# A change to a kernel

A Trainium2 kernel in Tile for eight cores. Each change is traced through the code before it is run; then its result is given, and at the end why.

## The inputs

From the reference program:

~~~python
kernel_name = 'mk_adaln_ffn_d1_seqx_r4_2280d0'
~~~

The reference program's inputs, by name, type and shape, before any split over the cores:

~~~text
x: bfloat16 [64, 64, 512]
cond_2048: bfloat16 [64, 512]
L0_cond_coupling: bfloat16 [512, 512]
L0_cond_bias: bfloat16 [512]
L0_ffn_gate_w: bfloat16 [8, 512]
L0_ffn_gate_bias: bfloat16 [8]
L0_ffn_shared_gw: bfloat16 [1408, 512]
L0_ffn_shared_dw: bfloat16 [512, 704]
L0_ffn_up_w: bfloat16 [8, 704, 512]
L0_ffn_down_w: bfloat16 [8, 512, 352]
~~~

## The kernel

This version passes the check below.

~~~python
import numpy as np
import concourse.bass as bass
from concourse import mybir
from concourse.masks import make_identity
F32 = mybir.dt.float32
BF = mybir.dt.bfloat16
U32 = mybir.dt.uint32
AF = mybir.ActivationFunctionType
OP = mybir.AluOpType
ET = mybir.EngineType
H, EPS, ALPHA, BETA, CL = 0.01, 0.08, 0.7, 0.8, 20.0
SHIFT = ALPHA / BETA
T = 64
GROUPS = [16, 16, 16, 12, 4]
ALL = [list(range(8))]
CS = [H / 2, H / 2, H, H / 6]
def linear_forms():
    e = np.eye(6)
    d, p, q, q2, q3, q4 = e
    a1, a2 = H / 2 * EPS, H * EPS
    p2 = p + a1 * (q - BETA * p)
    p3 = p + a1 * (q2 - BETA * p2)
    p4 = p + a2 * (q3 - BETA * p3)
    g1 = H / 2 * (d - p)
    d2 = q + H / 2 * (d - p2)
    d3 = q + H * (d - p3)
    en = (q2 + 2 * q3 - q) / 3 + H / 6 * (d - p4)
    pn = (p2 + 2 * p3 + p4 - p) / 3 + a2 / 6 * (q4 - BETA * p4)
    return np.stack([g1, d2, d3, en, pn])
LF = linear_forms()
KU = [-c / 3 for c in CS]
KV = [CS[0] + 1.0, CS[1], CS[2], CS[3] + 1.0 / 3]
def input_shard_spec():
    c = ("core_a", "core_b", "hbm")
    return {"x": (c, None, None), "cond_2048": (c, None)}
class Tasks:
    def __init__(self):
        self.q = {"pe": [], "act": [], "dve": [], "pool": []}
        self.now = 0
    def add(self, eng, cost, fn, deps=()):
        t = {"cost": cost, "fn": fn, "deps": list(deps), "at": None}
        self.q[eng].append(t)
        return t
    def run(self, eng, budget):
        Q = self.q[eng]
        while Q and Q[0]["cost"] <= budget and all(d["at"] is not None and d["at"] < self.now for d in Q[0]["deps"]):
            t = Q.pop(0)
            t["fn"]()
            t["at"] = self.now
            budget -= t["cost"]
    def flush(self):
        while any(self.q.values()):
            self.now += 1
            for e in ("pe", "act", "dve", "pool"):
                self.run(e, 2000)
def kernel(tc, ins, outs):
    nc = tc.nc
    V, S, G, PE = nc.vector, nc.scalar, nc.gpsimd, nc.tensor
    x, cond, out = ins["x"], ins["cond_2048"], outs[0]
    with tc.sbuf_pool(name="const", bufs=1) as cp, tc.sbuf_pool(name="wk", bufs=3) as wk, \
         tc.sbuf_pool(name="fw", bufs=4) as fw, tc.sbuf_pool(name="grp", bufs=2) as gp, \
         tc.psum_pool(name="ps", bufs=1) as pp, tc.psum_pool(name="gu", bufs=3) as pgu, \
         tc.psum_pool(name="acc", bufs=1) as pacc, tc.psum_pool(name="misc", bufs=1) as pm:
        CT = cp.tile([128, 4, 512], BF, name="CT")
        nc.sync.dma_start_transpose(out=CT[:], in_=ins["L0_cond_coupling"][:, :])
        XT = cp.tile([128, 4, 512], BF, name="XT")
        nc.sync.dma_start_transpose(out=XT[:], in_=x[:, :, :].rearrange("b t n -> (b t) n"))
        cb = cp.tile([8, 512], BF, name="cb")
        nc.scalar.dma_start(out=cb[:], in_=cond[:, :])
        bb = cp.tile([4, 128], BF, name="bb")
        nc.scalar.dma_start(out=bb[:], in_=ins["L0_cond_bias"].rearrange("(a b) -> a b", b=128))
        gwb = cp.tile([8, 512], BF, name="gwb")
        nc.scalar.dma_start(out=gwb[:], in_=ins["L0_ffn_gate_w"][:, :])
        gbias = cp.tile([128, 8], BF, name="gbias")
        nc.gpsimd.dma_start(out=gbias[:], in_=ins["L0_ffn_gate_bias"].rearrange("(o e) -> o e", o=1).to_broadcast([128, 8]))
        SGT = cp.tile([128, 4, 1408], BF, name="SGT")
        nc.sync.dma_start_transpose(out=SGT[:], in_=ins["L0_ffn_shared_gw"][:, :])
        SDT = cp.tile([128, 6, 512], BF, name="SDT")
        for j in range(5):
            nc.sync.dma_start_transpose(out=SDT[:, j:j + 1, :], in_=ins["L0_ffn_shared_dw"][:, j * 128:j * 128 + 128])
        UPT = [cp.tile([128, 4, 704], BF, name=f"UPT{e}") for e in range(8)]
        DNT = [cp.tile([128, 3, 512], BF, name=f"DNT{e}") for e in range(8)]
        for e in range(8):
            nc.sync.dma_start_transpose(out=UPT[e][:], in_=ins["L0_ffn_up_w"][e, :, :])
            for j in range(2):
                nc.sync.dma_start_transpose(out=DNT[e][:, j:j + 1, :], in_=ins["L0_ffn_down_w"][e, :, j * 128:j * 128 + 128])
        identf = cp.tile([128, 128], F32, name="identf")
        make_identity(nc, identf[:])
        identb = cp.tile([128, 128], BF, name="identb")
        V.tensor_copy(identb[:], identf[:])
        rag = cp.tile([128, 8, 4, 96], BF, name="rag")
        for e in range(8):
            nc.scalar.dma_start(out=rag[:, e, :, :], in_=ins["L0_ffn_down_w"][e, :, 256:352].rearrange("(a p) h -> p a h", p=128))
        rags = cp.tile([128, 4, 64], BF, name="rags")
        nc.scalar.dma_start(out=rags[:], in_=ins["L0_ffn_shared_dw"][:, 640:704].rearrange("(a p) h -> p a h", p=128))
        cbf = cp.tile([8, 512], F32, name="cbf")
        V.tensor_copy(cbf[:], cb[:])
        bbf = cp.tile([4, 128], F32, name="bbf")
        V.tensor_copy(bbf[:], bb[:])
        gwf = cp.tile([8, 512], F32, name="gwf")
        V.tensor_copy(gwf[:], gwb[:])
        gbf = cp.tile([128, 8], F32, name="gbf")
        V.tensor_copy(gbf[:], gbias[:])
        mps = pm.tile([128, 512], F32, name="mps")
        for k in range(4):
            PE.transpose(mps[:, k * 8:k * 8 + 8], cbf[:, k * 128:(k + 1) * 128], identf[:8, :8])
        PE.transpose(mps[:, 32:36], bbf[:, :], identf[:4, :4])
        for k in range(4):
            PE.transpose(mps[:, 64 + k * 8:72 + k * 8], gwf[:, k * 128:(k + 1) * 128], identf[:8, :8])
        qraw0 = cp.tile([128, 4, 8], F32, name="qraw0")
        V.tensor_copy(qraw0[:], mps[:, 0:32].rearrange("p (a b) -> p a b", a=4))
        p0 = cp.tile([128, 32], F32, name="p0")
        V.tensor_scalar(p0[:], mps[:, 0:32], -SHIFT, None, OP.add)
        biasS = cp.tile([128, 4], F32, name="biasS")
        V.tensor_scalar(biasS[:], mps[:, 32:36], -SHIFT, None, OP.add)
        GWT = cp.tile([128, 4, 8], F32, name="GWT")
        V.tensor_copy(GWT[:], mps[:, 64:96].rearrange("p (a b) -> p a b", a=4))
        Q3 = [cp.tile([128, 4, 8, 4], F32, name=f"Q3_{i}") for i in range(6)]
        for t_ in Q3:
            V.memset(t_[:], 0.0)
        DL = [cp.tile([128, 4, 32, 4], F32, name=f"DL{i}") for i in range(2)]
        for t_ in DL:
            G.memset(t_[:], 0.0)
            for s in range(4):
                G.memset(t_[:, s, :, 0:1], KU[s])
                G.memset(t_[:, s, :, 2:3], KV[s])
        DD = cp.tile([128, T, 4, 32], F32, name="DD")
        for s in range(4):
            for k in range(4):
                eng = (V, G)[k % 2]
                eng.tensor_scalar(DD[:, :, s, k * 8:k * 8 + 8].rearrange("p t b -> p b t"), XT[:, k, :].rearrange("p (b t) -> p b t", t=T),
                                  biasS[:, k:k + 1], float(LF[s, 0]), OP.add, OP.mult)
        iota8i = cp.tile([128, 8], mybir.dt.int32, name="iota8i")
        G.iota(iota8i[:], pattern=[[1, 8]], base=0, channel_multiplier=0)
        iota8 = cp.tile([128, 8], F32, name="iota8")
        V.tensor_copy(iota8[:], iota8i[:])
        every_out = out[:, :, :].rearrange("(r b) t n -> t b r n", b=8)
        TK = Tasks()
        def weight_tasks():
            for e in range(9):
                psr = {}
                w = 96 if e < 8 else 64
                def tr(e=e, psr=psr, w=w):
                    psr["t"] = pm.tile([128, 512], BF, name="mps")
                    for a in range(4):
                        src = rag[:, e, a, :] if e < 8 else rags[:, a, :]
                        PE.transpose(psr["t"][:w, a * 128:(a + 1) * 128], src, identb[:])
                def ev(lo, e=e, psr=psr, w=w):
                    dst = DNT[e][:w, 2, lo:lo + 256] if e < 8 else SDT[:w, 5, lo:lo + 256]
                    S.activation(dst, psr["t"][:w, lo:lo + 256], AF.Copy)
                a_ = TK.add("pe", 250, tr, [prev_ev] if e else [])
                TK.add("act", 310, lambda f=ev: f(0), [a_])
                prev_ev = TK.add("act", 310, lambda f=ev: f(256), [a_])
            return prev_ev
        def ffn(t0, ts, QF):
            n = ts * 8
            L = {}
            xn = gp.tile([128, 512], BF, name="xn")
            for i in range(ts):
                nc.sync.dma_start(out=xn[i * 8:i * 8 + 8, :], in_=x[:, t0 + i, :])
            QB = gp.tile([128, 4, 128], BF, name="QB")
            for c in range(2):
                tqb = TK.add("act", 310, lambda c=c: S.activation(QB[:, 2 * c:2 * c + 2, :n], QF[:, 2 * c:2 * c + 2, :n], AF.Copy))
            def tl(nm, shape, dt=F32):
                L[nm] = gp.tile(shape, dt, name=nm)
                return L[nm]
            def gate():
                L["lg"] = pm.tile([128, 512], F32, name="mps")
                for k in range(4):
                    PE.matmul(L["lg"][:n, 0:8], QF[:, k, :n], GWT[:, k, :], start=(k == 0), stop=(k == 3))
            def gact():
                S.activation(tl("lt", [128, 8])[:n], L["lg"][:n, 0:8], AF.Tanh, scale=0.5)
                S.activation(tl("ls", [128, 8])[:n], L["lg"][:n, 0:8], AF.Silu)
                S.activation(tl("lg_", [128, 8])[:n], L["lg"][:n, 0:8], AF.Copy)
            steps = [
                ("pool", lambda: G.tensor_scalar(tl("lm", [128, 8])[:n], L["lg_"][:n], -1.0, 0.0, OP.min, OP.add)),
                ("pool", lambda: G.tensor_scalar(tl("mk", [128, 8])[:n], L["lg_"][:n], -1.0, 0.0, OP.is_lt, OP.add)),
                ("pool", lambda: G.tensor_scalar(tl("s1", [128, 8])[:n], L["lt"][:n], 0.5, 0.5, OP.mult, OP.add)),
                ("dve", lambda: V.reciprocal(tl("lr", [128, 8])[:n], L["lm"][:n])),
                ("pool", lambda: G.tensor_tensor(tl("s2", [128, 8])[:n], L["ls"][:n], L["lr"][:n], OP.mult)),
                ("pool", lambda: G.tensor_tensor(tl("s3", [128, 8])[:n], L["s2"][:n], L["s1"][:n], OP.subtract)),
                ("pool", lambda: G.tensor_tensor(tl("s4", [128, 8])[:n], L["s3"][:n], L["mk"][:n], OP.mult)),
                ("pool", lambda: G.tensor_tensor(tl("sc", [128, 8])[:n], L["s4"][:n], L["s1"][:n], OP.add)),
                ("pool", lambda: G.tensor_tensor(tl("sb", [128, 8])[:n], L["sc"][:n], gbf[:n], OP.add)),
                ("dve", lambda: V.max(tl("mx", [128, 8])[:n], L["sb"][:n])),
                ("dve", lambda: V.max_index(tl("mi", [128, 8], U32)[:n], L["mx"][:n], L["sb"][:n])),
                ("dve", lambda: V.tensor_copy(tl("mif", [128, 2])[:n], L["mi"][:n, 0:2])),
                ("dve", lambda: V.scalar_tensor_tensor(tl("o1", [128, 8])[:n], iota8[:n], L["mif"][:n, 0:1], L["sc"][:n], OP.is_equal, OP.mult)),
                ("dve", lambda: V.scalar_tensor_tensor(tl("o2", [128, 8])[:n], iota8[:n], L["mif"][:n, 1:2], L["sc"][:n], OP.is_equal, OP.mult)),
                ("pool", lambda: G.tensor_tensor(tl("ws", [128, 8])[:n], L["o1"][:n], L["o2"][:n], OP.add)),
                ("dve", lambda: V.reduce_sum(tl("wsum", [128, 1])[:n], L["ws"][:n], axis=mybir.AxisListType.X)),
                ("dve", lambda: V.reciprocal(tl("wr", [128, 1])[:n], L["wsum"][:n])),
                ("dve", lambda: V.tensor_scalar(tl("we", [128, 8], BF)[:n], L["ws"][:n], L["wr"][:n, 0:1], None, OP.mult)),
            ]
            tg0 = TK.add("pe", 400, gate, [tqb] + ([self_prev["misc"]] if self_prev["misc"] else []))
            tga = TK.add("act", 300, gact, [tg0])
            prev, peng = tga, "act"
            for eng, f in steps:
                t_ = TK.add(eng, 75 if eng == "dve" else 150, f, [prev] if eng != peng else [])
                prev, peng = t_, eng
            tl("WE", [128, 8, 128], BF)
            tcp = prev
            for hf in range(2):
                def wmm(hf=hf):
                    L["wps"] = pm.tile([128, 512], F32, name="mps")
                    for e in range(4):
                        ee = hf * 4 + e
                        PE.matmul(L["wps"][:, e * 128:e * 128 + n], L["we"][:n, ee:ee + 1].to_broadcast([n, 128]), identb[:n, :n], start=True, stop=True)
                tm_ = TK.add("pe", 220, wmm, [tcp])
                for e2 in range(2):
                    def wcp(hf=hf, e2=e2):
                        S.activation(L["WE"][:, hf * 4 + e2 * 2:hf * 4 + e2 * 2 + 2, :n],
                                     L["wps"][:].rearrange("p (a b) -> p a b", a=4)[:, e2 * 2:e2 * 2 + 2, :n], AF.Copy)
                    tcp = TK.add("act", 310, wcp, [tm_])
            self_prev["misc"] = tcp
            tWE = tcp
            jobs = []
            for j in range(6):
                w = 128 if j < 5 else 64
                jobs.append((SGT, 704 + j * 128, j * 128, w, SDT[:w, j, :], None))
            for e in range(8):
                for j in range(3):
                    w = 128 if j < 2 else 96
                    jobs.append((UPT[e], j * 128, 352 + j * 128, w, DNT[e][:w, j, :], e))
            nj = len(jobs)
            st = [dict() for _ in jobs]
            dn_t = []
            def down_task(i, W, w, dn, e):
                def down():
                    if i == 0:
                        L["acc"] = pacc.tile([128, 512], F32, name="acc")
                    if i == 0:
                        PE.matmul(L["acc"][:n, :], identb[:n, :n], xn[:n, :], start=True, stop=False)
                    PE.matmul(L["acc"][:n, :], st[i]["h"][:w, :n], dn, start=False, stop=(i == nj - 1))
                deps = [st[i]["th"]]
                if i == 0 and self_prev["acc"]:
                    deps.append(self_prev["acc"])
                st[i]["td"] = TK.add("pe", 264, down, deps)
            LAG = 3
            for i, (W, go, uo, w, dn, e) in enumerate(jobs):
                d0 = [tqb]
                hist = self_prev["h"]
                if len(hist) >= 3:
                    d0.append(hist[-3])
                def mmp(hf, k0, i=i, W=W, os=(go, uo), w=w):
                    if hf == 0 and k0 == 0:
                        st[i]["gu"] = pgu.tile([128, 2, 128], F32, name="gu")
                    o = os[hf]
                    for k in range(k0, k0 + 2):
                        PE.matmul(st[i]["gu"][:w, hf, :n], W[:, k, o:o + w], QB[:, k, :n], start=(k == 0), stop=(k == 3))
                for hf in range(2):
                    for k0 in (0, 2):
                        t2 = TK.add("pe", 132, lambda hf=hf, k0=k0, f=mmp: f(hf, k0), d0)
                def act(i=i, w=w):
                    st[i]["sg"] = fw.tile([128, 128], BF, name="sg")
                    S.activation(st[i]["sg"][:w, :n], st[i]["gu"][:w, 0, :n], AF.Silu)
                t3 = TK.add("act", 160, act, [t2])
                half = [(0, n)] if n <= 64 else [(0, 64), (64, n)]
                def hmul(lo, hi, i=i, w=w):
                    if lo == 0:
                        st[i]["h"] = fw.tile([128, 128], BF, name="h")
                    V.tensor_tensor(st[i]["h"][:w, lo:hi], st[i]["sg"][:w, lo:hi], st[i]["gu"][:w, 1, lo:hi], OP.mult)
                for lo, hi in half:
                    t4 = TK.add("dve", 135, lambda lo=lo, hi=hi, f=hmul: f(lo, hi), [t3])
                self_prev["h"].append(t4)
                st[i]["th"] = t4
                if e is not None:
                    def wmul(i=i, w=w, e=e):
                        h2 = fw.tile([128, 128], BF, name="h2")
                        G.tensor_tensor(h2[:w, :n], st[i]["h"][:w, :n], L["WE"][:w, e, :n], OP.mult)
                        st[i]["h"] = h2
                    st[i]["th"] = TK.add("pool", 383, wmul, [t4, tWE])
                if i >= LAG:
                    down_task(i - LAG, *[jobs[i - LAG][a] for a in (0, 3, 4, 5)])
            for i in range(nj - LAG, nj):
                down_task(i, *[jobs[i][a] for a in (0, 3, 4, 5)])
            last = st[nj - 1]["td"]
            res = tl("res", [128, 512], BF)
            for c in range(2):
                lastd = TK.add("act", 270, lambda c=c: S.activation(res[:n, c * 256:(c + 1) * 256], L["acc"][:n, c * 256:(c + 1) * 256], AF.Copy), [last])
            self_prev["acc"] = lastd
            def send():
                every = gp.tile([128, 8, 512], BF, name="every")
                with tc.collective(replica_groups=ALL, shared_outs=[every[:n]], sems=1) as cc:
                    (recv,) = cc.sems
                    inc = cc.remote_dma_broadcast_einops(every[:n], res[:n], remote_sem=recv, repeat="R p f -> S p R f")
                    cc.wait_inc(recv, inc, acquire=[every[:n]])
                for i in range(ts):
                    nc.sync.dma_start(out=every_out[t0 + i], in_=every[i * 8:i * 8 + 8, :, :])
            TK.add("pool", 300, send, [lastd])
        self_prev = {"misc": None, "acc": None, "h": []}
        CH = [(0, 1), (1, 2), (2, 4)]
        with tc.manual_schedule(engines={ET.PE, ET.Activation, ET.DVE, ET.Pool}):
            self_prev["misc"] = weight_tasks()
            q3 = Q3[0]
            for c in range(3):
                V.tensor_copy(q3[:, :, :, c + 1], qraw0[:])
            qi = 1
            par = 0
            D = DL[0]
            def sc(nm, src, c):
                t_ = wk.tile([128, 32], F32, name=nm)
                S.activation(t_[:], src, AF.Copy, scale=float(c))
                return t_
            def add(nm, a, b):
                t_ = wk.tile([128, 32], F32, name=nm)
                G.tensor_tensor(t_[:], a, b, OP.add)
                return t_
            def vec(q3_):
                return q3_[:, :, :, 1].rearrange("p a b -> p (a b)")
            def gam1(D, t, p):
                V.scalar_tensor_tensor(D[:, 0, :, 3], p[:], float(LF[0, 1]), DD[:, t, 0, :], OP.mult, OP.add)
            p = p0
            gam1(D, 0, p)
            g2 = add("gm2", sc("g2", p[:], LF[1, 1])[:], DD[:, 0, 1, :])
            thsrc = qraw0
            t0 = 0
            first = True
            for ts in GROUPS:
                QF = gp.tile([128, 4, 128], F32, name="QF", bufs=3)
                for t in range(t0, t0 + ts):
                    for s in range(4):
                        TK.now += 1
                        th = []
                        for lo, hi in CH:
                            th_ = wk.tile([128, hi - lo, 8], BF, name=f"th{lo}")
                            src = thsrc[:, lo:hi, :] if s == 0 else q3[:, lo:hi, :, 1]
                            S.activation(th_[:], src, AF.Tanh)
                            th += [th_[:, i, :] for i in range(hi - lo)]
                        qv = vec(q3)
                        if s == 0:
                            if t > 0:
                                S.activation(QFp[:, :, qcol:qcol + 8], q3[:, :, :, 1], AF.Copy)
                            g3 = sc("g3", p[:], LF[2, 1])
                            g4 = sc("g4", p[:], LF[3, 1])
                            aq = sc("aq", qv, LF[3, 2])
                        elif s == 1:
                            x1 = sc("x1", qv, LF[2, 3])
                            x2 = sc("x2", qv, LF[3, 3])
                            pc = sc("pc", p[:], LF[4, 1])
                            cq = sc("cq", vec(qbase), LF[4, 2])
                        elif s == 2:
                            y1 = sc("y1", qv, LF[3, 4])
                            y2 = sc("y2", qv, LF[4, 4])
                            x3 = sc("x3", vec(q3prev), LF[4, 3])
                        TK.run("act", (170, 170, 310, 310)[s])
                        if s == 3:
                            pacc_ = wk.tile([128, 32], F32, name="pac")
                            V.scalar_tensor_tensor(pacc_[:], qv, float(LF[4, 5]), P2[:], OP.mult, OP.add)
                        As = wk.tile([128, 4, 8, 4], F32, name="As")
                        Af, qf = (a.rearrange("p a b c -> p (a b c)") for a in (As[:], q3[:]))
                        dfl = D[:, s, :, :].rearrange("p a b -> p (a b)")
                        if s == 0:
                            V.tensor_tensor_scan(Af[:, 0:64], qf[:, 0:64], dfl[:, 0:64], 0.0, OP.mult, OP.add)
                            V.tensor_tensor_scan(Af[:, 64:128], qf[:, 64:128], dfl[:, 64:128], 0.0, OP.mult, OP.add)
                            V.scalar_tensor_tensor(D[:, 1, :, 3], qv, float(LF[1, 2]), g2[:], OP.mult, OP.add)
                        else:
                            V.tensor_tensor_scan(Af[:], qf[:], dfl[:], 0.0, OP.mult, OP.add)
                            if s < 3:
                                TK.run("dve", 170)
                        if s == 0:
                            t3 = add("t3", add("gm3", g3[:], DD[:, t, 2, :])[:], qv)
                            e0 = add("e0", add("gm4", g4[:], DD[:, t, 3, :])[:], aq[:])
                            qbase = q3
                        elif s == 1:
                            G.tensor_tensor(D[:, 2, :, 3], t3[:], x1[:], OP.add)
                            e1 = add("e1", e0[:], x2[:])
                            P0 = add("P0", pc[:], cq[:])
                        elif s == 2:
                            G.tensor_tensor(D[:, 3, :, 3], e1[:], y1[:], OP.add)
                            P2 = add("P2", add("P1", P0[:], x3[:])[:], y2[:])
                        else:
                            pn = wk.tile([128, 32], F32, name="pn")
                            G.tensor_scalar(pn[:], pacc_[:], CL - SHIFT, -CL - SHIFT, OP.min, OP.max)
                            p = pn
                            if t + 1 < T:
                                Dn = DL[(t + 1) % 2]
                                gam1(Dn, t + 1, p)
                                g2 = add("gm2", sc("g2", p[:], LF[1, 1])[:], DD[:, t + 1, 1, :])
                        q3prev = q3
                        if s:
                            TK.run("pool", 390)
                        icw = [pp.tile([128, 4, hi - lo, 8], F32, name=f"ic{lo}") for lo, hi in CH]
                        ic = [a[:, 0, :, :] for a in icw]
                        def dst(m):
                            return icw[m][:, :, 0, :] if m < 2 else icw[2][:, :, m - 2, :]
                        def mm(m, k):
                            PE.matmul(dst(m), CT[:, k, m * 128:(m + 1) * 128], th[k].unsqueeze(1).to_broadcast([128, 4, 8]), start=(k == 0 and m != 3), stop=(k == 3), skip_group_check=True)
                        for k in range(2):
                            for m in range(4):
                                mm(m, k)
                        for m in range(4):
                            for k in (2, 3):
                                mm(m, k)
                        TK.run("pe", 490)
                        if s < 3:
                            qn = Q3[qi % 6]
                            qi += 1
                            for i, (lo, hi) in enumerate(CH):
                                w = (hi - lo) * 8
                                icf = ic[i].rearrange("p a b -> p (a b)")
                                V.scalar_tensor_tensor(qn[:, lo:hi, :, 1:4].rearrange("p a b c -> p (a b) c"),
                                                       icf.unsqueeze(2).to_broadcast([128, w, 3]), CS[s],
                                                       As[:, lo:hi, :, 3].rearrange("p a b -> p (a b)").unsqueeze(2).to_broadcast([128, w, 3]), OP.mult, OP.add)
                            q3 = qn
                        else:
                            qraw = wk.tile([128, 4, 8], F32, name="qraw")
                            for i, (lo, hi) in enumerate(CH):
                                V.scalar_tensor_tensor(qraw[:, lo:hi, :], ic[i], CS[s], As[:, lo:hi, :, 3], OP.mult, OP.add)
                            qn = Q3[qi % 6]
                            qi += 1
                            for lo, hi in ((0, 2), (2, 4)):
                                V.tensor_scalar(qn[:, lo:hi, :, 1:4].rearrange("p a b c -> p (a b) c"),
                                                qraw[:, lo:hi, :].rearrange("p a b -> p (a b)").unsqueeze(2).to_broadcast([128, 16, 3]), CL, -CL, OP.min, OP.max)
                            q3 = qn
                            thsrc = qraw
                            QFp, qcol = QF, (t - t0) * 8
                            if t + 1 < T:
                                D = Dn
                        TK.run("dve", 140)
                if t == T - 1:
                    S.activation(QFp[:, :, qcol:qcol + 8], q3[:, :, :, 1], AF.Copy)
                TK.now += 1
                print("TASKS", t0, {k: (len(v), sum(a["cost"] for a in v)) for k, v in TK.q.items()}, flush=True)
                pend = (t0, ts, QF)
                t0 += ts
                if t == T - 1:
                    ffn(*pend)
                else:
                    ffn(*pend)
            TK.flush()
~~~

## The check

Each version is built for the chip and then run in the instruction-level simulator with its race detector on. The run must end, and the outputs must be finite and agree with the reference within bounds. A version can fail by a data race, a semaphore race, a deadlock, NaN or inf, wrong values, a read of memory that it has not written, or a refusal by the build. The simulator fills memory that was never written with NaN and refuses most reads of bytes that still belong to an earlier tile. Tile gives a tile its slot at its first write; tiles of one tag take their slots in the order in which the code first writes them, while other ready work may be reordered; a deadlock over slots is found when the kernel is built.

## Change 1, to the kernel above

~~~diff
--- before.py
+++ after.py
@@ -37,17 +37,24 @@
     def __init__(self):
         self.q = {"pe": [], "act": [], "dve": [], "pool": []}
         self.now = 0
-    def add(self, eng, cost, fn, deps=()):
-        t = {"cost": cost, "fn": fn, "deps": list(deps), "at": None}
+    def add(self, eng, cost, fn, deps=(), after=()):
+        t = {"cost": cost, "fn": fn, "deps": list(deps), "after": list(after), "at": None}
         self.q[eng].append(t)
         return t
+    def ready(self, t):
+        return all(d["at"] is not None and d["at"] < self.now for d in t["deps"]) and all(d["at"] is not None for d in t["after"])
     def run(self, eng, budget):
         Q = self.q[eng]
-        while Q and Q[0]["cost"] <= budget and all(d["at"] is not None and d["at"] < self.now for d in Q[0]["deps"]):
-            t = Q.pop(0)
-            t["fn"]()
-            t["at"] = self.now
-            budget -= t["cost"]
+        i = 0
+        while i < min(len(Q), 12):
+            if Q[i]["cost"] <= budget and self.ready(Q[i]):
+                t = Q.pop(i)
+                t["fn"]()
+                t["at"] = self.now
+                budget -= t["cost"]
+                i = 0
+            else:
+                i += 1
     def flush(self):
         while any(self.q.values()):
             self.now += 1
@@ -194,26 +201,6 @@
             ]
             tg0 = TK.add("pe", 400, gate, [tqb] + ([self_prev["misc"]] if self_prev["misc"] else []))
             tga = TK.add("act", 300, gact, [tg0])
-            prev, peng = tga, "act"
-            for eng, f in steps:
-                t_ = TK.add(eng, 75 if eng == "dve" else 150, f, [prev] if eng != peng else [])
-                prev, peng = t_, eng
-            tl("WE", [128, 8, 128], BF)
-            tcp = prev
-            for hf in range(2):
-                def wmm(hf=hf):
-                    L["wps"] = pm.tile([128, 512], F32, name="mps")
-                    for e in range(4):
-                        ee = hf * 4 + e
-                        PE.matmul(L["wps"][:, e * 128:e * 128 + n], L["we"][:n, ee:ee + 1].to_broadcast([n, 128]), identb[:n, :n], start=True, stop=True)
-                tm_ = TK.add("pe", 220, wmm, [tcp])
-                for e2 in range(2):
-                    def wcp(hf=hf, e2=e2):
-                        S.activation(L["WE"][:, hf * 4 + e2 * 2:hf * 4 + e2 * 2 + 2, :n],
-                                     L["wps"][:].rearrange("p (a b) -> p a b", a=4)[:, e2 * 2:e2 * 2 + 2, :n], AF.Copy)
-                    tcp = TK.add("act", 310, wcp, [tm_])
-            self_prev["misc"] = tcp
-            tWE = tcp
             jobs = []
             for j in range(6):
                 w = 128 if j < 5 else 64
@@ -235,9 +222,33 @@
                 deps = [st[i]["th"]]
                 if i == 0 and self_prev["acc"]:
                     deps.append(self_prev["acc"])
-                st[i]["td"] = TK.add("pe", 264, down, deps)
+                st[i]["td"] = TK.add("pe", 264, down, deps, [st[i - 1]["td"]] if i else [])
+            rt = {}
+            def routing():
+                prev, peng = tga, "act"
+                for eng, f in steps:
+                    t_ = TK.add(eng, 75 if eng == "dve" else 150, f, [prev] if eng != peng else [], [prev] if eng == peng else [])
+                    prev, peng = t_, eng
+                tl("WE", [128, 8, 128], BF)
+                tcp = prev
+                for hf in range(2):
+                    def wmm(hf=hf):
+                        L["wps"] = pm.tile([128, 512], F32, name="mps")
+                        for e in range(4):
+                            ee = hf * 4 + e
+                            PE.matmul(L["wps"][:, e * 128:e * 128 + n], L["we"][:n, ee:ee + 1].to_broadcast([n, 128]), identb[:n, :n], start=True, stop=True)
+                    tm_ = TK.add("pe", 220, wmm, [tcp])
+                    for e2 in range(2):
+                        def wcp(hf=hf, e2=e2):
+                            S.activation(L["WE"][:, hf * 4 + e2 * 2:hf * 4 + e2 * 2 + 2, :n],
+                                         L["wps"][:].rearrange("p (a b) -> p a b", a=4)[:, e2 * 2:e2 * 2 + 2, :n], AF.Copy)
+                        tcp = TK.add("act", 310, wcp, [tm_])
+                self_prev["misc"] = tcp
+                rt["tWE"] = tcp
             LAG = 3
             for i, (W, go, uo, w, dn, e) in enumerate(jobs):
+                if i == 2:
+                    routing()
                 d0 = [tqb]
                 hist = self_prev["h"]
                 if len(hist) >= 3:
@@ -248,20 +259,21 @@
                     o = os[hf]
                     for k in range(k0, k0 + 2):
                         PE.matmul(st[i]["gu"][:w, hf, :n], W[:, k, o:o + w], QB[:, k, :n], start=(k == 0), stop=(k == 3))
+                t2 = None
                 for hf in range(2):
                     for k0 in (0, 2):
-                        t2 = TK.add("pe", 132, lambda hf=hf, k0=k0, f=mmp: f(hf, k0), d0)
+                        t2 = TK.add("pe", 132, lambda hf=hf, k0=k0, f=mmp: f(hf, k0), d0, [t2] if t2 else ([self_prev["gu"]] if self_prev["gu"] else []))
+                self_prev["gu"] = t2
                 def act(i=i, w=w):
                     st[i]["sg"] = fw.tile([128, 128], BF, name="sg")
                     S.activation(st[i]["sg"][:w, :n], st[i]["gu"][:w, 0, :n], AF.Silu)
                 t3 = TK.add("act", 160, act, [t2])
-                half = [(0, n)] if n <= 64 else [(0, 64), (64, n)]
                 def hmul(lo, hi, i=i, w=w):
                     if lo == 0:
                         st[i]["h"] = fw.tile([128, 128], BF, name="h")
                     V.tensor_tensor(st[i]["h"][:w, lo:hi], st[i]["sg"][:w, lo:hi], st[i]["gu"][:w, 1, lo:hi], OP.mult)
-                for lo, hi in half:
-                    t4 = TK.add("dve", 135, lambda lo=lo, hi=hi, f=hmul: f(lo, hi), [t3])
+                hs, h2s = self_prev["hc"], self_prev["h2c"]
+                t4 = TK.add("dve", 200, lambda f=hmul: f(0, n), [t3], [hs[-4]()] if len(hs) >= 4 else [])
                 self_prev["h"].append(t4)
                 st[i]["th"] = t4
                 if e is not None:
@@ -269,7 +281,11 @@
                         h2 = fw.tile([128, 128], BF, name="h2")
                         G.tensor_tensor(h2[:w, :n], st[i]["h"][:w, :n], L["WE"][:w, e, :n], OP.mult)
                         st[i]["h"] = h2
-                    st[i]["th"] = TK.add("pool", 383, wmul, [t4, tWE])
+                    st[i]["th"] = tw = TK.add("pool", 383, wmul, [t4, rt["tWE"]], [h2s[-4]()] if len(h2s) >= 4 else [])
+                    h2s.append(lambda i=i: st[i]["td"])
+                    hs.append(lambda tw=tw: tw)
+                else:
+                    hs.append(lambda i=i: st[i]["td"])
                 if i >= LAG:
                     down_task(i - LAG, *[jobs[i - LAG][a] for a in (0, 3, 4, 5)])
             for i in range(nj - LAG, nj):
@@ -288,7 +304,7 @@
                 for i in range(ts):
                     nc.sync.dma_start(out=every_out[t0 + i], in_=every[i * 8:i * 8 + 8, :, :])
             TK.add("pool", 300, send, [lastd])
-        self_prev = {"misc": None, "acc": None, "h": []}
+        self_prev = {"misc": None, "acc": None, "h": [], "gu": None, "hc": [], "h2c": []}
         CH = [(0, 1), (1, 2), (2, 4)]
         with tc.manual_schedule(engines={ET.PE, ET.Activation, ET.DVE, ET.Pool}):
             self_prev["misc"] = weight_tasks()
@@ -311,8 +327,6 @@
             def gam1(D, t, p):
                 V.scalar_tensor_tensor(D[:, 0, :, 3], p[:], float(LF[0, 1]), DD[:, t, 0, :], OP.mult, OP.add)
             p = p0
-            gam1(D, 0, p)
-            g2 = add("gm2", sc("g2", p[:], LF[1, 1])[:], DD[:, 0, 1, :])
             thsrc = qraw0
             t0 = 0
             first = True
@@ -331,55 +345,51 @@
                         if s == 0:
                             if t > 0:
                                 S.activation(QFp[:, :, qcol:qcol + 8], q3[:, :, :, 1], AF.Copy)
+                            g2 = sc("g2", p[:], LF[1, 1])
                             g3 = sc("g3", p[:], LF[2, 1])
-                            g4 = sc("g4", p[:], LF[3, 1])
-                            aq = sc("aq", qv, LF[3, 2])
+                            cq = sc("cq", qv, LF[4, 2])
                         elif s == 1:
                             x1 = sc("x1", qv, LF[2, 3])
-                            x2 = sc("x2", qv, LF[3, 3])
+                            aq = sc("aq", vec(qbase), LF[3, 2])
+                            g4 = sc("g4", p[:], LF[3, 1])
                             pc = sc("pc", p[:], LF[4, 1])
-                            cq = sc("cq", vec(qbase), LF[4, 2])
                         elif s == 2:
+                            x2 = sc("x2", vec(q3prev), LF[3, 3])
                             y1 = sc("y1", qv, LF[3, 4])
+                            x3 = sc("x3", vec(q3prev), LF[4, 3])
                             y2 = sc("y2", qv, LF[4, 4])
-                            x3 = sc("x3", vec(q3prev), LF[4, 3])
-                        TK.run("act", (170, 170, 310, 310)[s])
+                        TK.run("act", (170, 170, 170, 550)[s])
+                        if s == 0:
+                            gam1(D, t, p)
+                        elif s == 1:
+                            V.scalar_tensor_tensor(D[:, 1, :, 3], vec(qbase), float(LF[1, 2]), gm2[:], OP.mult, OP.add)
+                        As = wk.tile([128, 4, 8, 4], F32, name="As")
+                        Af, qf = (a.rearrange("p a b c -> p (a b c)") for a in (As[:], q3[:]))
+                        dfl = D[:, s, :, :].rearrange("p a b -> p (a b)")
+                        for lo in (0, 64):
+                            V.tensor_tensor_scan(Af[:, lo:lo + 64], qf[:, lo:lo + 64], dfl[:, lo:lo + 64], 0.0, OP.mult, OP.add)
                         if s == 3:
                             pacc_ = wk.tile([128, 32], F32, name="pac")
                             V.scalar_tensor_tensor(pacc_[:], qv, float(LF[4, 5]), P2[:], OP.mult, OP.add)
-                        As = wk.tile([128, 4, 8, 4], F32, name="As")
-                        Af, qf = (a.rearrange("p a b c -> p (a b c)") for a in (As[:], q3[:]))
-                        dfl = D[:, s, :, :].rearrange("p a b -> p (a b)")
+                        TK.run("dve", (0, 205, 205, 205)[s])
                         if s == 0:
-                            V.tensor_tensor_scan(Af[:, 0:64], qf[:, 0:64], dfl[:, 0:64], 0.0, OP.mult, OP.add)
-                            V.tensor_tensor_scan(Af[:, 64:128], qf[:, 64:128], dfl[:, 64:128], 0.0, OP.mult, OP.add)
-                            V.scalar_tensor_tensor(D[:, 1, :, 3], qv, float(LF[1, 2]), g2[:], OP.mult, OP.add)
-                        else:
-                            V.tensor_tensor_scan(Af[:], qf[:], dfl[:], 0.0, OP.mult, OP.add)
-                            if s < 3:
-                                TK.run("dve", 170)
-                        if s == 0:
+                            gm2 = add("gm2", g2[:], DD[:, t, 1, :])
                             t3 = add("t3", add("gm3", g3[:], DD[:, t, 2, :])[:], qv)
-                            e0 = add("e0", add("gm4", g4[:], DD[:, t, 3, :])[:], aq[:])
                             qbase = q3
                         elif s == 1:
                             G.tensor_tensor(D[:, 2, :, 3], t3[:], x1[:], OP.add)
-                            e1 = add("e1", e0[:], x2[:])
+                            e0 = add("e0", add("gm4", g4[:], DD[:, t, 3, :])[:], aq[:])
                             P0 = add("P0", pc[:], cq[:])
                         elif s == 2:
+                            e1 = add("e1", e0[:], x2[:])
                             G.tensor_tensor(D[:, 3, :, 3], e1[:], y1[:], OP.add)
                             P2 = add("P2", add("P1", P0[:], x3[:])[:], y2[:])
                         else:
                             pn = wk.tile([128, 32], F32, name="pn")
                             G.tensor_scalar(pn[:], pacc_[:], CL - SHIFT, -CL - SHIFT, OP.min, OP.max)
                             p = pn
-                            if t + 1 < T:
-                                Dn = DL[(t + 1) % 2]
-                                gam1(Dn, t + 1, p)
-                                g2 = add("gm2", sc("g2", p[:], LF[1, 1])[:], DD[:, t + 1, 1, :])
                         q3prev = q3
-                        if s:
-                            TK.run("pool", 390)
+                        TK.run("pool", (390, 0, 160, 550)[s])
                         icw = [pp.tile([128, 4, hi - lo, 8], F32, name=f"ic{lo}") for lo, hi in CH]
                         ic = [a[:, 0, :, :] for a in icw]
                         def dst(m):
@@ -415,9 +425,7 @@
                             q3 = qn
                             thsrc = qraw
                             QFp, qcol = QF, (t - t0) * 8
-                            if t + 1 < T:
-                                D = Dn
-                        TK.run("dve", 140)
+                            D = DL[(t + 1) % 2]
                 if t == T - 1:
                     S.activation(QFp[:, :, qcol:qcol + 8], q3[:, :, :, 1], AF.Copy)
                 TK.now += 1
~~~

### Trace

1. Diff in order.
- `Tasks`: `add` gains `after`. `run` scans the first 12 tasks instead of only the head.
- The routing tasks move into `routing()`, called at `i == 2`. They touch PSUM tag `mps` (1 buffer) and SBUF `WE`.
- `down` gains an `after` chain, on PSUM tag `acc`.
- The `gu` matmuls gain a chain through `self_prev["gu"]`.
- `hmul` becomes one task over `(0, n)` at cost 200, with an `after` from `hs[-4]`. `wmul` gets one from `h2s[-4]`. These touch `h`, `h2` and `sg` (4 buffers each).
- Main chain: `gam1` and the write of `D[:, 1, :, 3]` move, and `g2`, `gm2`, `aq`, `g4`, `cq`, `x2`, `e0`, `e1` move between sub-steps. Every scan is split in two. The budgets change.
- The final `D = Dn` becomes `D = DL[(t + 1) % 2]`.

2. Main chain, s = 0. `g2 = sc("g2", p[:], LF[1, 1])` precedes `gm2 = add("gm2", g2[:], DD[:, t, 1, :])`. `gam1(D, t, p)` writes column 3 of `D[:, 0]` before the scan reads it. At t = 0, D is `DL[0]` and p is `p0`. At t = 1, D is `DL[1]`, whose other columns were set by the memsets. At t = 63 the rebinding to `DL[0]` is never used. All values are defined before use.

3. s = 1. `D[:, 1, :, 3]` takes `vec(qbase)` and `gm2`. `qbase = q3` was set in s = 0, so this is the same q as the old `qv`. `aq` also uses `qbase`. `g4` and `pc` use p, which is rebound only in s = 3. `P0` adds the s = 0 `cq` to `pc`.

4. s = 2 and s = 3. `x2` and `x3` read `vec(q3prev)`, the q3 of s = 1, where `x2` formerly read `qv`. `e1` adds `e0` and `x2` before `D[:, 3, :, 3]` is written. `P2` is formed in s = 2 and read by `pac` in s = 3. The Q3 ring has six entries and the oldest read is one sub-step back. Each `wk` tag is written once per t (`As` and the th tags four times) with three buffers, and its readers come before the reuse in code. The sums are the same, so the values do not change.

5. Split scans. Does cutting at 64 alter the recurrence? Every fourth element of `q3` (column 0) is zero, which restarts the product, and 64 is a multiple of 4. Initial value 0.0 is therefore equivalent, and s = 0 was already split this way.

6. Can the window break accumulation in `gu`? Each of the four tasks has the previous one as `after`, so the order is hf0/k0, hf0/k2, hf1/k0, hf1/k2. The Trainium skill states that a starting matmul clears the written-bits of the whole bank × quadrants; hf1 starts only once hf0 is complete, so hf0's data stay. `acc` starts only at `i == 0`, and every later `down` follows `td(i-1)`.

7. `gu` slots (3). `d0` holds `hist[-3]`, which is hmul(i-3) with a strictly earlier `at`. That is the last reader of the reused slot.

8. `mps`, one slot. Order: the `tr`/`ev` pairs, then gate, gact, wmm0, two wcp, wmm1, two wcp. The gate waits on `self_prev["misc"]`, the previous last wcp. wmm0 follows the last routing step, itself behind gact. Does a dependency on only the second of two copies suffice? Both copies become ready together at equal cost 310, and the scan takes the earlier one first, so the first is always issued by then.

9. Ragged weights. ACT now affords a 310 task only in s = 3 (550), so one `ev` runs per t. After t = 15, sixteen are done (e = 0..7). `tr` for e = 8 runs at t = 16 and its two `ev` at t = 16 and 17. Could `down` for job 5 read `SDT[:64, 5]` sooner? Both group-0 QB casts cost 310 and stand behind those two `ev` in the ACT queue. They run about t = 18 and 19, and every `gu` waits on `tqb`. The reads come later.

10. `h` slots (4). For job 4 `hs[-4]` is job 0's `td`, added at iteration 3, so the lambda finds it. For job 10 it is wmul(6). Could hmul(10) overtake hmul(9), which needs td(5)? hmul(10) needs gu(10), which needs hmul(7). td(5) stands ahead of gu(9) in the PE queue and is ready once hmul(5) and td(4) are issued. A budget remnant can delay it by about a round, while gu(10) still needs act and then hmul in later rounds. So td(5) is issued first.

11. Group edge. hmul(0') to hmul(3') follow wmul(26..29). hmul(4') follows td(0'), which follows the `acc` copies, which follow td(29). That is monotone. `h2` at job i follows td(i-4). `sg` at act(i) reuses job i-4's slot, whose hmul precedes hmul(i-3) on DVE. No slot waits on a reader issued later on these engines.

12. Does a window of 12 ever fill with blocked tasks? On DVE the nine routing steps leave three places for hmul(2..4). On PE two blocked wmm leave ten, and progress there does not need wmm until job 6's `td`. On Pool the routing steps stand before the wmuls needing `tWE`. Largest costs fit: gate 400 in 490, hmul 200 in 205, wmul 383 in 390, send 300 in 550. The flush allows 2000.

13. Routing order. Same-engine neighbours use `after` and cross-engine ones `deps`, so the chain is total. `rt["tWE"]` is set at i = 2 and read first at i = 6.

14. Two-buffer `gp` tags. QB of group g+2 enters the ACT window only near the end of group g+1, after group g's `gu` matmuls. `xn` of group 4 is loaded at the call after t = 63, perhaps before group 2's `down(0)`. That DMA then waits, but `down(0)` needs only PE and ACT work and its own earlier load, so no cycle forms. QF has three buffers; group 4's reuse at t = 61 follows group 1's cast and gate, about t = 40.

15. Legality. `hmul` has one PSUM input and writes SBUF. The moved adds on GpSimd touch SBUF only. No new tag is made, so space does not grow.

16. Weighing: no fault was followed to a failure. The riskiest change is the out-of-order issue over the 4-slot `h` and `h2` tags, closed by `[hs[-4]()] if len(hs) >= 4 else []` and its `h2s` twin, with the `td` chain. The remaining risk is a slot order under budget remnants. The forecast is a pass.

Verdict before the run: it passes the check (chance of passing: 77 in 100).

### Result

The version passed the check.

## Why change 1 passed

A near version deadlocked:

~~~text
concourse.bass_interp.DeadlockException: Deadlock detected!
Tile xn_12251 (needed by I-12252, InstDMACopy from kernel.py::167) is waiting for a slot of tag 'xn' (without tag= or offset=, a tile's tag is its name) of pool 'grp' (bufs=2); all of that tag's slots are held by xn_6403, xn_9750.
Tile h_5264 (needed by I-5265, InstTensorTensor from kernel.py::275) is waiting for a slot of tag 'h' (without tag= or offset=, a tile's tag is its name) of pool 'fw' (bufs=4); all of that tag's slots are held by h_4995, h_5048, h_5098, h_5208.
If the tiles on a line above must be live at the same time, raise bufs= for their tag or give some of them another tag.
[cut]
~~~

From that version to this one:

~~~diff
--- before.py
+++ after.py
@@ -269,11 +269,10 @@
                     S.activation(st[i]["sg"][:w, :n], st[i]["gu"][:w, 0, :n], AF.Silu)
                 t3 = TK.add("act", 160, act, [t2])
-                half = [(0, n)]
                 def hmul(lo, hi, i=i, w=w):
                     if lo == 0:
                         st[i]["h"] = fw.tile([128, 128], BF, name="h")
                     V.tensor_tensor(st[i]["h"][:w, lo:hi], st[i]["sg"][:w, lo:hi], st[i]["gu"][:w, 1, lo:hi], OP.mult)
-                for lo, hi in half:
-                    t4 = TK.add("dve", 200, lambda lo=lo, hi=hi, f=hmul: f(lo, hi), [t3])
+                hs, h2s = self_prev["hc"], self_prev["h2c"]
+                t4 = TK.add("dve", 200, lambda f=hmul: f(0, n), [t3], [hs[-4]()] if len(hs) >= 4 else [])
                 self_prev["h"].append(t4)
                 st[i]["th"] = t4
@@ -283,5 +282,9 @@
                         G.tensor_tensor(h2[:w, :n], st[i]["h"][:w, :n], L["WE"][:w, e, :n], OP.mult)
                         st[i]["h"] = h2
-                    st[i]["th"] = TK.add("pool", 383, wmul, [t4, rt["tWE"]])
+                    st[i]["th"] = tw = TK.add("pool", 383, wmul, [t4, rt["tWE"]], [h2s[-4]()] if len(h2s) >= 4 else [])
+                    h2s.append(lambda i=i: st[i]["td"])
+                    hs.append(lambda tw=tw: tw)
+                else:
+                    hs.append(lambda i=i: st[i]["td"])
                 if i >= LAG:
                     down_task(i - LAG, *[jobs[i - LAG][a] for a in (0, 3, 4, 5)])
@@ -302,5 +305,5 @@
                     nc.sync.dma_start(out=every_out[t0 + i], in_=every[i * 8:i * 8 + 8, :, :])
             TK.add("pool", 300, send, [lastd])
-        self_prev = {"misc": None, "acc": None, "h": [], "gu": None}
+        self_prev = {"misc": None, "acc": None, "h": [], "gu": None, "hc": [], "h2c": []}
         CH = [(0, 1), (1, 2), (2, 4)]
         with tc.manual_schedule(engines={ET.PE, ET.Activation, ET.DVE, ET.Pool}):
~~~

The place that could most easily break is the four-slot `h` tag once `run` may issue a ready task from any of the first 12 positions. A fifth `h` tile gets its slot only when an older one has had its last read, by `down` on PE or `wmul` on Pool. If `hmul` is issued before that reader, DVE waits, and the main chain behind it on DVE waits too.

In the near version `hmul` had only `[t3]`. Its build stopped with `h_5264` needed by I-5265, an `InstTensorTensor`, and all four slots held. The message does not name the readers; likely they stood later in code, behind main-chain work needing DVE. The `xn` line is likely the same stall.

This version adds `[hs[-4]()] if len(hs) >= 4 else []`, so the last reader of the tile four jobs back is issued first; `[h2s[-4]()]` does the same for `h2`. The kernel before the change needed neither: its queue issued only the head, and `down` of job i-4 stood before job i's `gu` matmuls on PE.

The deciding rule, that slots are granted at first write and slot deadlocks are found at build, comes from the check's statement and the message.

On a chip. No chip run of this version is shown, and a pass in the simulator leaves that open.

The trace in hindsight. The forecast was right. Step 10 decided it, with step 11 across groups: both take `hs[-4]` to the reader that frees the slot.

Step 11's "`h2` at job i follows td(i-4)" does not come from `h2s` for every job. `h2s` holds expert jobs only, so its entry is td(i-4) from job 10; jobs 6 to 9 of the first group have no `h2s` wait, and in later groups they take the previous group's td(26) to td(29) from it, but they follow td(i-4) through `hmul(i)` and its `hs[-4]`. The slots are still covered.

Step 14 is false where it says that "`down(0)` needs only PE and ACT work". Its `deps = [st[i]["th"]]` is `hmul(0)` on DVE, which after the first group also follows the previous group's `wmul(26)` on Pool. That no cycle formed is shown by the pass.

Step 10's "A budget remnant can delay it by about a round" and step 14's "about t = 40" are estimates. Step 11's "precedes hmul(i-3) on DVE" quotes no line. The pass settles that no slot order hung the build.

To carry over. When an in-order task queue is changed to issue ready tasks out of order, check for each multi-buffer tag that the last reader of the tile being replaced is issued before the new tile's first write, since queue order may have been the only thing ensuring it.
